# A change to a kernel

A Trainium2 kernel in raw Bass. Each change is traced through the code before it is run; then its result is given, and at the end why.

## The inputs

From the reference program:

~~~python
kernel_name = 'mk_seq_postln_d2_jaxref_r8_128fe3'
~~~

The reference program's inputs, by name, type and shape:

~~~text
L0_attn_x: float32 [16, 256, 128]
L0_attn_Wqkv: float32 [128, 384]
L0_attn_Wproj: float32 [128, 128]
L0_attn_bproj: float32 [128]
L0_attn_q_scale: float32 [8]
L0_attn_k_scale: float32 [8]
L0_ffn_gate_w: float32 [16, 128]
L0_ffn_w1: float32 [16, 128, 512]
L0_ffn_w2: float32 [16, 512, 128]
L1_attn_Wq: float32 [128, 128]
L1_attn_Wk: float32 [128, 128]
L1_attn_Wv: float32 [128, 1024]
L1_attn_Wo: float32 [1024, 128]
L1_ffn_cn_w1: float32 [128, 128]
L1_ffn_cn_b1: float32 [128]
L1_ffn_cn_w2: float32 [128, 64]
L1_ffn_cn_b2: float32 [64]
L1_ffn_cn_w3: float32 [64, 32]
L1_ffn_cn_b3: float32 [32]
L1_ffn_cn_w4: float32 [32, 1]
L1_ffn_cn_b4: float32 [1]
L1_ffn_gc_w1: float32 [128, 64]
L1_ffn_gc_b1: float32 [64]
L1_ffn_gc_w2: float32 [64, 32]
L1_ffn_gc_b2: float32 [32]
L1_ffn_gc_w3: float32 [32, 1]
L1_ffn_gc_b3: float32 [1]
L1_ffn_adaptive_range: float32 [1]
~~~

## The kernel

This version passes the check below. Parts that the changes do not touch are left out, as marked.

~~~python
from contextlib import ExitStack
import concourse.bass as bass
from concourse import mybir
FP32 = mybir.dt.float32
BF16 = mybir.dt.bfloat16
I32 = mybir.dt.int32
U32 = mybir.dt.uint32
ALU = mybir.AluOpType
ACT = mybir.ActivationFunctionType
AX = mybir.AxisListType
P = 128
B, N, C = 16, 256, 128
NB = N // P
T = B * N
H, HD = 16, 8
DV = 64
PAIRS = H // 2
QUADS = H // 4
# ... lines 19 to 21 left out
E, FF = 16, 512
CAP = int(1.25 * T / E)
CAP += CAP % 2
SLOTS = E * CAP
FC = FF // P
class Steps:
    def __init__(self, eng, sem, per_batch):
        self.eng, self.sem, self.per_batch = eng, sem, per_batch
    def batch(self, b):
        self.base, self.n = b * self.per_batch, 0
        return self
    def did(self, ins):
        ins.then_inc(self.sem, 1)
        self.n += 1
    def wait(self):
        self.eng.wait_ge(self.sem, self.base + self.n)
    def end(self):
        assert self.n == self.per_batch, (self.n, self.per_batch)
def at_least(eng, sem, value):
    if not isinstance(value, int) or value > 0:
        eng.wait_ge(sem, value)
# ... lines 43 to 45 left out
    for sem, value in waits:
        at_least(eng, sem, value)
def pipelined(eng, step, ahead, behind, total=B, unroll=2, first=0):
# ... lines 49 to 57 left out
def real(b):
    return not isinstance(b, int) or 0 <= b < B
def unrolled(step, ahead, behind):
    for b in range(-ahead, B + behind):
        step(b, b // 2, b % 2)
# ... lines 63 to 75 left out
def constants(nc, k, gate_w, q_scale, k_scale):
    with ExitStack() as ctx:
        sb = lambda name, shape, dt: ctx.enter_context(nc.sbuf_tensor(name, shape, dt))
        sem = lambda name: ctx.enter_context(nc.semaphore(name))
        iota_base = sb("iota_base", [P, E], I32)
        iota_back = sb("iota_back", [P, E], I32)
        iota_dump = sb("iota_dump", [P, T // P], I32)
# ... lines 83 to 89 stand in the diff
        @block.sync
        def _(sp):
            sp.dma_start(gate_rows[:, :], gate_w).then_inc(loaded, 16)
            sp.dma_start(k["qks"][:, :], q_scale[None, :].broadcast_to([P, HD])).then_inc(loaded, 16)
            sp.dma_start(ks[:, :], k_scale[None, :].broadcast_to([P, HD])).then_inc(loaded, 16)
        @block.gpsimd
        def _(pool):
            pool.memset(k["ident"][:, :], 0.0).then_inc(filled, 1)
            pool.memset(k["tri_bf"][:, :], 1.0).then_inc(filled, 1)
            pool.memset(k["corner"][:, :], 0.0).then_inc(filled, 1)
            pool.iota(iota_base[:, :], pattern=[[CAP, E]], base=0, channel_multiplier=0).then_inc(filled, 1)
            pool.iota(iota_back[:, :], pattern=[[-1, E]], base=E, channel_multiplier=0).then_inc(filled, 1)
            pool.iota(iota_dump[:, :], pattern=[[P, T // P]], base=SLOTS, channel_multiplier=1).then_inc(filled, 1)
# ... lines 103 to 108 left out
            for half in range(2):
                rows = k["corner"][64 * half:64 * half + 64, :].rearrange("p (a b) -> p a b", b=P)
                pool.affine_select(out=rows, in_=rows, compare_op=ALU.is_ge, fill=-1e30,
                                   base=0, pattern=[[0, 2], [-1, P]], channel_multiplier=1).then_inc(cut, 1)
        @block.tensor
# ... lines 114 to 120 stand in the diff
            s.did(dve.memset(k["ones"][:, :], 1.0))
            s.did(dve.memset(k["ones_bf"][:, :].bitcast(I32), 0x3F803F80))
# ... lines 123 to 129 stand in the diff
            s.did(dve.tensor_copy(k["slots_before"][:, :], iota_base[:, :]))
            s.did(dve.tensor_copy(k["dump"][:, :], iota_dump[:, :]))
            s.wait()
            s.did(dve.tensor_scalar(k["slots_before"][:, :], k["slots_before"][:, :], -1.0, None, ALU.add))
# ... lines 134 to 141 left out
def l0_layer(nc, k, x, Wqkv, Wproj, bproj, w1, w2, x1_d, disp_d):
    SC = 4 * N
    CHUNKS = QUADS * NB
    RING = 4
# ... lines 146 to 151 stand in the diff
        sb = lambda name, shape, dt: ctx.enter_context(nc.sbuf_tensor("l0_" + name, shape, dt))
        pb = lambda name, shape, dt: ctx.enter_context(nc.psum_tensor("l0_" + name, shape, dt))
# ... lines 154 to 161 stand in the diff
        xT = [sb(f"xT{i}", [P, N], FP32) for i in two]
        sq = sb("sq", [P, NB, 2 * C], FP32)
        ms = sb("ms", [P, G2], FP32)
# ... lines 165 to 175 left out
        att = sb("att", [P, NB * C], FP32)
        attT = sb("attT", [P, N], FP32)
        y = sb("y", [P, NB, C], FP32)
# ... lines 179 to 190 stand in the diff
        slots = sb("slots", [P, NB, E], FP32)
        choices = sb("choices", [P, NB, E], FP32)
        picked = sb("picked", [P, NB], FP32)
        above = sb("above", [P, T // P], FP32)
        apart = sb("apart", [P, NB], FP32)
        moved = sb("moved", [P, NB], FP32)
        esum = sb("esum", [P, T // P], FP32)
        prob = sb("prob", [P, T // P], FP32)
        sidx = [sb(f"sidx{i}", [P, NB], U32) for i in two]
        ps_s = [pb(f"ps_s{i}", [P, SC], FP32) for i in two]
        ps_o = pb("ps_o", [P, 2 * N], FP32)
        ps_a = [pb(f"ps_a{i}", [P, 512], FP32) for i in two]
        ps_b = pb("ps_b", [P, 512], FP32)
        w_qkv_in, w_in, cleared, w_val_set = (sem(n) for n in ("w_qkv_in", "w_in", "cleared", "w_val_set"))
        v_ones, weight_step = sem("v_ones"), sem("weight_step")
        x_in, xr_in = [sem(f"x_in{i}") for i in two], [sem(f"xr_in{i}") for i in two]
        xT_ps, xT_sb, qk_ps, sq_sb, v_ps, v_sb = (sem(n) for n in ("xT_ps", "xT_sb", "qk_ps", "sq_sb", "v_ps", "v_sb"))
        norm_step, qkT_ps, hi_sb = (sem(n) for n in ("norm_step", "qkT_ps", "hi_sb"))
        split_step, lo_sb = sem("split_step"), sem("lo_sb")
# ... lines 210 to 225 stand in the diff
        @block.sync
        def _(sp):
            sp.dma_start(w_qkv[:, :], Wqkv).then_inc(w_qkv_in, 16)
            def early_loads(b):
                if b == 0:
                    for n in range(SLOTS // (5 * P)):
                        part = disp_d[n * 5 * P:(n + 1) * 5 * P, :].rearrange("(p a) c -> p (a c)", a=5)
                        sp.dma_start(part, k["zeros"][:, :]).then_inc(disp_zero, 16)
                if b == 1:
                    for e, (w1_e, w2_e) in enumerate(zip(k["w1"], k["w2"])):
                        sp.dma_start(w1_e[:, :], w1[e]).then_inc(k["w_in"][e], 16)
                        sp.dma_start(w2_e[:, :, :], w2[e].rearrange("(f p) c -> p f c", p=P)).then_inc(k["w_in"][e], 16)
            def step(b, hb, p):
# ... lines 239 to 242 left out
                if real(b):
                    if real(b - 2):
                        sp.wait_ge(ln_step, (b - 2) * LN + 1)
                    sp.dma_start(xr[p][:, :, :], rows(x, b)).then_inc(xr_in[p], 16)
                early_loads(b)
                if real(b + 2):
# ... lines 249 to 251 left out
                    else:
                        sp.wait_ge(scores_ps, (b + 3 - RINGS) * CHUNKS)
                    sp.wait_ge(hi_sb, b + 3)
                    load_slots(sp, 0, parts[p], q_ring[i], k_ring[i], stacks_in[i])
                    sp.wait_ge(split_step, (b + 3) * SPLIT)
                    load_slots(sp, 1, parts[p], q_ring[i], k_ring[i], stacks_in[i])
                    sp.wait_ge(lo_sb, b + 3)
                    load_slots(sp, 2, parts[p], q_ring[i], k_ring[i], stacks_in[i])
# ... lines 260 to 266 stand in the diff
        def _(pe):
            ident, ident_bf = k["ident"], k["ident_bf"]
# ... lines 269 to 281 left out
            def context(b, p, c):
                j, kb = divmod(c, NB)
                t, u = divmod(j, 2)
                if c == 0:
# ... lines 286 to 288 left out
                    pe.wait_ge(v_sb, (b + 1) * V_OUT)
                pe.wait_ge(probs_sb, b * CHUNKS + c + 1)
# ... lines 291 to 296 left out
            def step(b, hb, p):
                o = 1 - p
                for c in range(CHUNKS):
                    if c < CHUNKS - 1 and real(b):
                        scores(b, p, c + 1)
                    if c == 6 and real(b + 2):
                        pe.wait_ge(norm_step, (b + 3) * NORM)
# ... lines 304 to 307 left out
                    if c == 0 and real(b + 2):
                        pe.wait_ge(x_in[p], (hb + 2) * 16)
                        if real(b + 1):
                            pe.wait_ge(split_step, (b + 1) * SPLIT + 1)
                        for j in range(NB):
                            last = pe.transpose(ps_a[0][:, j * P:(j + 1) * P], xin[p][:, j, :], ident[:, :])
                        last.then_inc(xT_ps, 1)
                    if c == 0 and real(b - 1):
                        context(b - 1, o, CHUNKS - 1)
# ... lines 317 to 329 stand in the diff
                                                    o_sb[:, t * N + q * P:t * N + (q + 1) * P], ident[:, :])
                        last.then_inc(oT_ps, 1)
                    if c > 0 and real(b):
                        context(b, p, c - 1)
                    if c == CONTEXT_AT + 1 and real(b - 1):
                        pe.wait_ge(att_step, b * ATT)
                        for j in range(NB):
# ... lines 337 to 389 stand in the diff
                act.activation(probs[c % RING][:, :], ps_s[c % 2][:, :], ACT.Exp, bias=k["minus_bound"][:, :],
                               scale=SCALE).then_inc(probs_sb, 1)
            def step(b, hb, p):
                o = 1 - p
                for c in range(CHUNKS):
                    if c == 0 and real(b + 2):
                        act.wait_ge(xT_ps, b + 3)
                        at_least(act, v_ps, b + 1)
                        act.activation(xT[p][:, :], ps_a[0][:, 0:N], ACT.Copy).then_inc(xT_sb, 1)
                    if c == 0 and real(b - 1):
                        act.wait_ge(pv_done, b * CHUNKS)
                        at_least(act, oT_ps, b - 1)
                        act.activation(o_sb[:, :], ps_o[:, :], ACT.Copy).then_inc(o_out, 1)
                    if c == 1 and real(b + 2):
                        act.wait_ge(qk_ps, b + 3)
                        if real(b + 1):
# ... lines 406 to 419 stand in the diff
                            act.wait_ge(stacks_in[b % RINGS], ring_full(b))
                        act.activation(parts[p][:, 0, :], ps_a[0][:, :], ACT.Copy).then_inc(hi_sb, 1)
                    if c < CHUNKS - 1 and real(b):
# ... lines 423 to 431 stand in the diff
                        act.wait_ge(v_ps, b + 2)
                        at_least(act, pv_done, b * CHUNKS)
# ... lines 434 to 449 stand in the diff
            over = lambda a, n: a.unsqueeze(2).broadcast_to([P, a.shape[1], n])
            each = lambda a: a.unsqueeze(1).broadcast_to([P, NB, a.shape[1]])
            def roots(b):
                s = norm
                s.wait()
                s.did(dve.tensor_scalar(nr_y[:, :].bitcast(I32), ms[:, :].bitcast(I32), -0.5, GUESS, ALU.mult, ALU.add))
# ... lines 456 to 467 left out
                s.did(dve.scalar_tensor_tensor(nr_t[:, :], nr_t[:, :], -40.0 / 3.0, nr_t[:, :], ALU.add, ALU.mult))
                s.wait()
                s.did(dve.scalar_tensor_tensor(rms[:, :], nr_t[:, :], 80.0, rms[:, :], ALU.add, ALU.mult))
            def over_rms(b):
                s = norm
                s.wait()
# ... lines 474 to 490 stand in the diff
                at_least(dve, rank_ps, b)
                s.did(dve.tensor_tensor(hot_bf[:, :, :], cand[:, :, :], over(first[:, :], E), ALU.is_equal))
                s.end()
# ... lines 494 to 503 stand in the diff
                kept_below = float((E + 1) * CAP)
                s.did(dve.tensor_tensor(choices[:, :, :], slots[:, :, :], hot_bf[:, :, :], ALU.mult))
                s.wait()
                s.did(dve.tensor_reduce(picked[:, :], choices[:, :, :], AX.X, ALU.add))
                s.wait()
                s.did(dve.scalar_tensor_tensor(above[:, cols], first[:, :], float(CAP), picked[:, :], ALU.mult, ALU.add))
                s.did(dve.tensor_tensor(apart[:, :], picked[:, :], dump[:, cols], ALU.subtract))
                s.wait()
                s.did(dve.scalar_tensor_tensor(moved[:, :], above[:, cols], kept_below, apart[:, :], ALU.is_lt, ALU.mult))
                s.did(dve.scalar_tensor_tensor(k["fetch"][:, cols], above[:, cols], kept_below, picked[:, :], ALU.is_lt, ALU.mult))
                s.wait()
                at_least(dve, sent[p], 16 * NB * hb)
# ... lines 516 to 524 stand in the diff
                s.did(dve.scalar_tensor_tensor(k["weight"][:, :], above[:, :], float((E + 1) * CAP), prob[:, :],
                                               ALU.is_lt, ALU.mult))
                s.end()
            def step(b, hb, p):
# ... lines 529 to 539 left out
                if real(b + 2):
                    s = norm.batch(b + 2)
                    dve.wait_ge(sq_sb, (b + 3) * NB)
                    s.did(dve.tensor_reduce(ms[:, :], sq[:, :, :].rearrange("p j (n w) -> p (j n) w", w=HD), AX.X, ALU.add))
                    roots(b + 2)
                if real(b - 1):
# ... lines 546 to 553 stand in the diff
                    s.wait()
                    at_least(dve, qkT_ps, b + 1)
                    for j in range(NB):
                        scale = nr_t[:, 2 * H * j:2 * H * (j + 1)].rearrange("p (s h) -> p s h", h=H // 2)
                        s.did(dve.tensor_tensor(qkn[p][:, j, :].rearrange("p (s w h) -> p s h w", s=4, h=H // 2),
                                                ps_a[j][:, 0:2 * C].rearrange("p (s h w) -> p s h w", s=4, w=HD),
# ... lines 560 to 566 left out
                if real(b - 1):
# ... lines 568 to 570 left out
                        s.did(dve.bn_stats(stats[:, j, :], y[:, j, :]))
                    s.wait()
# ... lines 573 to 580 stand in the diff
                    at_least(dve, lo_sb, b + 2)
                    s.did(dve.tensor_tensor(rest[:, :], ps_a[0][:, :], parts[p][:, 0, :], ALU.subtract))
# ... lines 583 to 605 stand in the diff
            for i in range(RINGS):
                pool.memset(k_ring[i][:, :, :].bitcast(FP32), 0.0).then_inc(cleared, 1)
# ... lines 608 to 610 left out
            for i in two:
                ones = vpad[i][:, :, :].rearrange("p j (q g w) -> p (j q) g w", q=QUADS, w=VW)[:, :, 0:8:2, HD]
                pool.memset(ones, 1.0).then_inc(v_ones, 1)
            def step(b, hb, p):
                o = 1 - p
                if real(b):
                    if b == 0:
                        pool.wait_ge(w_in, W_IN)
                    pool.wait_ge(xr_in[p], (hb + 1) * 16)
                    pool.tensor_tensor(xr[p][:, :, :], xr[p][:, :, :],
                                       b_proj[:, :].unsqueeze(1).broadcast_to([P, NB, C]), ALU.add).then_inc(xr_step, 1)
                if real(b - 1):
# ... lines 623 to 640 stand in the diff
    C2, C4 = C // 2, C // 4
    return {
        "w_qk_in": sb("w_qk_in", [P, 2 * C], FP32), "w_v": sb("w_v", [P, H * DV], FP32),
        "w_o": sb("w_o", [P, PAIRS, C], FP32),
        "sums": sb("sums", [P, QUADS, 32], FP32),
# ... lines 646 to 653 left out
def load_second_layer(pool, k, a, cleared, loaded):
# ... lines 655 to 662 left out
    for j in range(QUADS):
        pool.memset(k["sums"][:, j, j:32:QUADS], 1.0).then_inc(cleared, 1)
# ... lines 665 to 687 left out
    pool.wait_ge(cleared, 3 + QUADS)
def experts(nc, k, a, disp_d, eout_d):
    TILES = [(t, min(P, CAP - t)) for t in range(0, CAP, P)]
    FULL = CAP // P
    with ExitStack() as ctx:
        sb = lambda name, shape, dt: ctx.enter_context(nc.sbuf_tensor("ex_" + name, shape, dt))
        pb = lambda name, shape, dt: ctx.enter_context(nc.psum_tensor("ex_" + name, shape, dt))
        sem = lambda name: ctx.enter_context(nc.semaphore("ex_" + name))
# ... lines 696 to 707 left out
        w1_sb, w2_sb, w_in = k["w1"], k["w2"], k["w_in"]
        W = len(w1_sb)
        w1, w2 = a["L0_ffn_w1"], a["L0_ffn_w2"]
        real = lambda e: not isinstance(e, int) or 0 <= e < E
# ... lines 712 to 721 left out
        def _(sp):
            def step(e, he, q):
# ... lines 724 to 732 left out
                if real(e) and real(e + W):
                    wait_apart(sp, k, (y_ps, e + 1))
                    sp.dma_start(w1_sb[q][:, :], expert(w1, e + W)).then_inc(w_in[q], 16)
                    sp.dma_start(w2_sb[q][:, :, :], expert(w2, e + W).rearrange("(f p) c -> p f c", p=P)).then_inc(w_in[q], 16)
            pipelined(sp, step, 3, 0, E, W)
            for i in two:
                sp.wait_ge(ye_out[i], LOADS * E // 2)
        @block.tensor
        def _(pe):
            def step(e, he, q):
                p, o = q % 2, 1 - q % 2
                half = lambda d: (he * W + q + d) // 2 if isinstance(he, int) else he * (W // 2) + (q + d) // 2
                if real(e + 1):
                    qn = (q + 1) % W
                    pe.wait_ge(w_in[qn], ((he + (q + 1) // W) + 1) * 32)
# ... lines 748 to 771 left out
        def _(act):
            def step(e, he, q):
# ... lines 774 to 788 left out
        def _(dve):
            def step(e, he, q):
# ... lines 791 to 803 left out
def second_layer(nc, k, rden_d, x1_d, eout_d, out):
# ... lines 805 to 808 left out
    HB = GROUPS * GB
# ... lines 810 to 813 left out
    with ExitStack() as ctx:
        sb = lambda name, shape, dt: ctx.enter_context(nc.sbuf_tensor("l1_" + name, shape, dt))
        pb = lambda name, shape, dt: ctx.enter_context(nc.psum_tensor("l1_" + name, shape, dt))
        sem = lambda name: ctx.enter_context(nc.semaphore("l1_" + name))
# ... lines 818 to 825 left out
        xT = [sb(f"xT{i}", [P, N], FP32) for i in two]
# ... lines 827 to 855 left out
        v_ps, v_sb = sem("v_ps"), sem("v_sb")
# ... lines 857 to 860 left out
        x3 = k["x3"]
# ... lines 862 to 882 left out
        both, squares = sb("both", [P, 2, HB], FP32), sb("squares", [P, 2, HB], FP32)
        moments = sb("moments", [P, 2, ALL], FP32)
        mean_t, mean_sq = sb("mean_t", [P, ALL], FP32), sb("mean_sq", [P, ALL], FP32)
        var, rstd = sb("var", [P, HB], FP32), sb("rstd", [P, HB], FP32)
# ... lines 887 to 903 left out
        at = {pair: i for i, pair in enumerate(order)}
# ... lines 905 to 909 left out
        X2, X3, SPLIT, POW, V_OUT = 4 * NB, 1 + 3 * NB, 2, 2, 2 * NB
# ... lines 911 to 917 left out
        def _(sp):
# ... lines 919 to 924 left out
            def step(b):
                if real(b - 1):
# ... lines 927 to 931 left out
                    for u in two:
                        sp.dma_start(rrep[u * DV:(u + 1) * DV, :, :, :],
                                     src[u, :, 0:QUADS, :].unsqueeze(0).broadcast_to([DV, 2, QUADS, N])).then_inc(rrep_in, 16)
# ... lines 935 to 937 left out
                if real(b + 2):
# ... lines 939 to 942 left out
                    sp.wait_ge(split_step, (b + 3) * SPLIT)
# ... lines 944 to 956 left out
        def _(pe):
            ident, ident_bf = k["ident"], k["ident_bf"]
# ... lines 959 to 973 left out
            def values_of(b, n):
                if real(b):
# ... lines 976 to 978 left out
                    else:
                        pe.wait_ge(v_sb, b * V_OUT + n)
                    pe.matmul(ps_v[:, :], xT[b % 2][:, j * P:(j + 1) * P],
                              w_v[:, half * 512:(half + 1) * 512], start=True, stop=True).then_inc(v_ps, 1)
# ... lines 983 to 1006 left out
            def maxima_by_head(b, half):
                if real(b):
                    pe.wait_ge(combined, b * 2 + half + 1)
                    if half == 0:
                        if real(b + 1):
                            pe.wait_ge(split_step, (b + 1) * SPLIT + 1)
                        else:
                            pe.wait_ge(split_step, b * SPLIT + 1)
# ... lines 1015 to 1034 left out
            def context(b, c):
                if real(b):
                    if c == 0:
                        pe.wait_ge(v_sb, (b + 1) * V_OUT)
# ... lines 1039 to 1061 left out
            def project(b, j):
                if real(b):
                    if j == 0:
                        pe.wait_ge(v_sb, min(b + 3, B) * V_OUT)
                        if b < B - 1:
                            pe.wait_ge(divided, (b + 1) * QUADS)
                    for i in range(PAIRS):
                        if j == 0 and b == B - 1 and i % 2 == 0:
                            pe.wait_ge(divided, b * QUADS + i // 2 + 1)
# ... lines 1071 to 1074 left out
            def step(b):
# ... lines 1076 to 1125 left out
            def layer1(n, g):
                pe.wait_ge(x3T_sb, at[n, g] + 1)
# ... lines 1128 to 1132 left out
                pe.matmul(ps_1[at[n, g] % 2], w1[:, :], x3T[g][:, :], start=True, stop=True).then_inc(h1_ps, 1)
            def layer2(n, i):
                pe.wait_ge(h1_sb, at[n, 2 * i + 1] + 1)
                if n == 0 and i == 1:
                    pe.wait_ge(ctx_sb, B * QUADS)
# ... lines 1138 to 1259 left out
        def _(act):
            def exponential(b, c):
                if real(b):
                    act.wait_ge(key_ps, b * PRE + c + 1)
                    at_least(act, sum_ps, b * QUADS + c // 2 - P_RING // 2 + 1)
                    act.activation(probs[c % P_RING][:, :, 0:N + P], by_key[:, :, 0:N + P], ACT.Exp, scale=SCALE).then_inc(p_sb, 1)
            def x_out(b):
                if real(b):
                    act.wait_ge(xT_ps, b + 1)
                    at_least(act, v_ps, (b - 1) * V_OUT)
                    act.activation(xT[b % 2][:, :], ps_m[:, 0:N], ACT.Copy).then_inc(xT_sb, 1)
            def high_part(b):
                if real(b):
# ... lines 1273 to 1275 left out
                    act.activation(parts[b % 2][:, 0, :], ps_m[:, :], ACT.Copy).then_inc(hi_sb, 1)
            def values_out(b, n):
                if real(b):
                    j, half = divmod(n, 2)
                    act.wait_ge(v_ps, b * V_OUT + n + 1)
                    if n == 0:
                        at_least(act, ctx_ps, (b - 1) * QUADS)
                    act.activation(values[b % 2][:, j, half * 512:(half + 1) * 512], ps_v[:, :], ACT.Copy).then_inc(v_sb, 1)
            def context_out(b, j):
                if real(b):
                    act.wait_ge(ctx_ps, b * QUADS + j + 1)
                    at_least(act, wo_ps, b - 1)
                    act.activation(ctxs[b % 2][:, 2 * j:2 * j + 2, :], ps_c[:, :, :], ACT.Copy).then_inc(ctx_sb, 1)
# ... lines 1289 to 1293 left out
            def step(b):
# ... lines 1295 to 1346 left out
            def scale_last(s, g, blocks):
                for j in blocks:
                    t = s * HB + g * GB + j
                    last = act.activation(result[:, t, :], x3[:, t, :], ACT.Identity,
                                          bias=shift[:, t:t + 1], scale=factors[:, 0, t:t + 1])
# ... lines 1352 to 1439 left out
        def _(dve):
# ... lines 1441 to 1456 left out
            def add_expert(b):
                if real(b):
# ... lines 1459 to 1462 left out
                    for j in range(NB):
                        col = b * NB + j
# ... lines 1465 to 1515 left out
            def step(b):
# ... lines 1517 to 1708 left out
        def _(pool):
# ... lines 1710 to 1714 left out
                    pool.tensor_tensor(rstd, veps[:, :], k["minus_half"][:, 0:NB], ALU.pow).then_inc(pow_sem, 1)
# ... lines 1716 to 1721 left out
            def gather(b):
                if real(b):
# ... lines 1724 to 1727 left out
                    for j in range(NB):
                        pool.indirect_dma_start(out=eg[b % 2][:, j, :], out_offset=None, in_=eout_d,
                                                in_offset=bass.IndirectOffsetOnAxis(ap=index[:, j:j + 1], axis=0))\
# ... lines 1731 to 1735 left out
            def step(b):
# ... lines 1737 to 1793 left out
def program(nc, a, out, debug=None):
    x = a["L0_attn_x"].rearrange("b n c -> (b n) c")
    scratch = lambda name, shape, dt: nc.dram_tensor(name, shape, dt, kind="Internal").ap()
    x1_d = scratch("x1_d", [T, C], FP32) if not debug else debug["x1"]
    disp_d = scratch("disp_d", [SLOTS + T, C], FP32)
    eout_d = scratch("eout_d", [SLOTS, C], FP32) if not debug else debug["eout"]
    rden_d = scratch("rden_d", [2, P, N], FP32)
    with ExitStack() as ctx:
        sb = lambda name, shape, dt: ctx.enter_context(nc.sbuf_tensor(name, shape, dt))
        k = {
            "ident": sb("ident", [P, P], FP32), "ident_bf": sb("ident_bf", [P, P], BF16),
            "tri_bf": sb("tri_bf", [P, P], BF16), "ones_bf": sb("ones_bf", [P, P], BF16),
            "ones": sb("ones", [P, P], FP32), "corner": sb("corner", [P, 2 * P], BF16),
            "zeros": sb("zeros", [P, 5 * C], FP32), "minus_half": sb("minus_half", [P, 4], FP32),
            "backwards": sb("backwards", [P, E], FP32), "gate_T": sb("gate_T", [P, E], FP32),
# ... lines 1809 to 1812 left out
            "w_in": [ctx.enter_context(nc.semaphore(f"expert_in{i}")) for i in range(4)],
            "constants_set": ctx.enter_context(nc.semaphore("constants_set")),
# ... lines 1815 to 1818 left out
            "x3": sb("x3", [P, T // P, C], FP32),
# ... lines 1820 to 1849 left out
~~~

## The check

Each version is built for the chip and then run in the instruction-level simulator with its race detector on. The run must end, and the outputs must be finite and agree with the reference within bounds. A version can fail by a data race, a semaphore race, a deadlock, NaN or inf, wrong values, a read of memory that it has not written, or a refusal by the build. The simulator fills memory that was never written with NaN and refuses most reads of bytes that still belong to an earlier tile. The race detector takes semaphore waits and drains, with what follows from them, as order. Queue order serves between TensorE's matmuls and transposes, except in the row-tile case below; on another engine it does not order a compute instruction's write after an earlier compute instruction's read, whatever the distance. It also counts as data races, when nothing orders them, two engines on one PSUM bank and 32-partition quadrant, reads included; two matmuls from different row tiles of one tiling mode into one bank and quadrant; and two Pool instructions in which different Q7 cores both read or both write the same 16 partitions, the cores being counted from each operand's start partition. A wait on an engine's compute instruction covers its earlier compute instructions. Most reads of SBUF or PSUM bytes last written under another tensor's name are refused, padding included.

## Change 1, to the kernel above

~~~diff
--- before.py
+++ after.py
@@ -83,7 +83,7 @@
         gate_rows = sb("gate_rows", [E, C], FP32)
         ks = sb("ks_rep", [P, HD], FP32)
         small = sb("bound_parts", [P, 4], FP32)
-        gps = ctx.enter_context(nc.psum_tensor("gate_ps", [P, E], FP32))
+        gps = ctx.enter_context(nc.psum_tensor("gate_ps", [P, 2 * E], FP32))
         filled, cut, loaded = sem("filled"), sem("cut"), sem("loaded")
         gate_turned, step = sem("gate_turned"), sem("const_step")
         block = ctx.enter_context(nc.Block())
@@ -114,7 +114,9 @@
         def _(pe):
             pe.wait_ge(loaded, 48)
             pe.wait_ge(cut, 1)
-            pe.transpose(gps[:, :], gate_rows[:, :], k["ident"][0:E, 0:E]).then_inc(gate_turned, 1)
+            pe.transpose(gps[:, 0:E], gate_rows[:, :], k["ident"][0:E, 0:E]).then_inc(gate_turned, 1)
+            pe.wait_ge(step, 5)
+            pe.matmul(gps[:, E:2 * E], k["ones"][:, :], k["gate_T"][:, :], start=True, stop=True).then_inc(gate_turned, 1)
         @block.vector
         def _(dve):
             s = Steps(dve, step, 99).batch(0)
@@ -123,7 +125,9 @@
             s.did(dve.memset(k["minus_half"][:, :], -0.5))
             s.did(dve.memset(k["zeros"][:, :], 0.0))
             dve.wait_ge(gate_turned, 1)
-            s.did(dve.tensor_copy(k["gate_T"][:, :], gps[:, :]))
+            s.did(dve.tensor_copy(k["gate_T"][:, :], gps[:, 0:E]))
+            dve.wait_ge(gate_turned, 2)
+            s.did(dve.scalar_tensor_tensor(k["gate_T"][:, :], gps[:, E:2 * E], -1.0 / C, k["gate_T"][:, :], ALU.mult, ALU.add))
             dve.wait_ge(cut, 4)
             s.did(dve.tensor_copy(k["ident_bf"][:, :], k["ident"][:, :]))
             s.did(dve.tensor_copy(k["backwards"][:, :], iota_back[:, :]))
@@ -146,6 +150,7 @@
     VW = 2 * HD
     VQ = 8 * VW + VW
     G2 = NB * H * 2
+    VG = C + E
     def v_first(j):
         return VQ * j - VW * (j % 2)
     with ExitStack() as ctx:
@@ -154,8 +159,10 @@
         sem = lambda name: ctx.enter_context(nc.semaphore("l0_" + name))
         two = range(2)
         w_qkv = sb("w_qkv", [P, 3 * C], FP32)
-        w_val = sb("w_val", [P, C], FP32)
-        w_proj = sb("w_proj", [P, C], FP32)
+        w_val = sb("w_val", [P, VG], FP32)
+        w_proj = sb("w_proj", [P, VG], FP32)
+        b_col = sb("b_col", [P, 1], FP32)
+        gate_bias = sb("gate_bias", [P, E], FP32)
         b_proj = sb("b_proj", [P, C], FP32)
         xin = [sb(f"xin{i}", [P, NB, C], FP32) for i in two]
         xr = [sb(f"xr{i}", [P, NB, C], FP32) for i in two]
@@ -179,12 +186,12 @@
         stats = sb("stats", [P, NB, 6], FP32)
         mv = sb("mv", [P, NB, 2], FP32)
         veps = sb("veps", [P, NB], FP32)
-        rstd = sb("rstd", [P, NB], FP32)
+        rstd = sb("rstd", [P, T // P], FP32)
         x1 = [sb(f"x1_{i}", [P, NB, C], FP32) for i in two]
-        x1T = sb("x1T", [P, N], FP32)
+        of_x = [sb(f"of_x{i}", [P, NB, E], FP32) for i in range(4)]
+        logits = sb("logits", [P, NB, E], FP32)
         top = sb("top", [P, NB], FP32)
-        below = sb("below", [P, NB, E], FP32)
-        ex = k["x3"][:, 0:T // P * E // C, :].rearrange("p a b -> p (a b)").rearrange("p (n e) -> p n e", e=E)
+        below = k["x3"][:, 0:T // P * E // C, :].rearrange("p a b -> p (a b)").rearrange("p (n e) -> p n e", e=E)
         cand = sb("cand", [P, NB, E], FP32)
         first = sb("first", [P, NB], FP32)
         hot_bf = sb("hot_bf", [P, NB, E], BF16)
@@ -210,16 +217,17 @@
         stacks_in = [sem(f"stacks_in{i}") for i in range(RINGS)]
         scores_ps, probs_sb, pv_done, o_out = (sem(n) for n in ("scores_ps", "probs_sb", "pv_done", "o_out"))
         oT_ps, att_step, attT_ps, attT_sb, proj_ps = (sem(n) for n in ("oT_ps", "att_step", "attT_ps", "attT_sb", "proj_ps"))
-        xr_step, ln_step, pow_step, x1T_ps, x1T_sb = (sem(n) for n in ("xr_step", "ln_step", "pow_step", "x1T_ps", "x1T_sb"))
-        logit_ps, gate_step, exp_sb, rank_ps, rank_step = (sem(n) for n in ("logit_ps", "gate_step", "exp_sb", "rank_ps", "rank_step"))
+        xr_step, ln_step, pow_step, of_x_set = (sem(n) for n in ("xr_step", "ln_step", "pow_step", "of_x_set"))
+        gate_step, exp_sb, rank_ps, rank_step = (sem(n) for n in ("gate_step", "exp_sb", "rank_ps", "rank_step"))
+        fold_ps, fold_sb = sem("fold_ps"), sem("fold_sb")
         disp_zero = sem("disp_zero")
         x1_out, sent = [sem(f"x1_out{i}") for i in two], [sem(f"sent{i}") for i in two]
         block = ctx.enter_context(nc.Block())
-        NORM, SPLIT, ATT, LN, POW, GATE, RANK = 11 + 2 * NB, 2, 2, 1 + 2 * NB + NB, 2, 5, 9
-        CONTEXT_AT, GATES_AT = 1, 4
+        NORM, SPLIT, ATT, LN, POW, GATE, RANK = 11 + 2 * NB, 2, 2, 1 + 2 * NB + NB, 2, 6, 9
+        CONTEXT_AT = 1
         STATS = 1 + 2 * NB
         V_OUT = NB
-        W_IN = 16 * (1 + 2 * 4)
+        W_IN = 16 * (2 + 2 * 4)
         ring_full = lambda b: (b // RINGS + 1) * 16 * SLOT_LOADS
         def rows(dram, b):
             return dram[b * N:(b + 1) * N, :].rearrange("(j p) c -> p j c", p=P)
@@ -260,7 +268,7 @@
                 if real(b - 1):
                     sp.wait_ge(ln_step, b * LN)
                     sp.dma_start(rows(x1_d, b - 1), x1[o][:, :, :]).then_inc(x1_out[o], 16)
-            unrolled(step, 3, 2)
+            unrolled(step, 3, 1)
             for i in two:
                 sp.wait_ge(x1_out[i], 16 * B // 2)
         @block.tensor
@@ -317,13 +325,23 @@
                     if c == 0 and real(b + 2):
                         pe.wait_ge(xT_sb, b + 3)
                         at_least(pe, v_sb, (b + 1) * V_OUT)
+                        at_least(pe, of_x_set, b + 1)
                         for j in range(NB):
                             last = pe.matmul(ps_a[j][:, 0:2 * C], xT[p][:, j * P:(j + 1) * P], w_qkv[:, 0:2 * C],
                                              start=True, stop=True)
                         last.then_inc(qk_ps, 1)
+                        if b == -2:
+                            pe.wait_ge(w_in, W_IN)
+                            pe.transpose(ps_b[:, 0:P], w_proj[:, 0:C], ident[:, :]).then_inc(fold_ps, 1)
+                            pe.wait_ge(fold_sb, 2)
+                            pe.matmul(ps_b[:, 0:E], attT[:, 0:P], k["gate_T"][:, :], start=True, stop=True)
+                            pe.matmul(ps_b[:, E:2 * E], attT[:, P:2 * P], k["gate_T"][:, :], start=True, stop=True)\
+                              .then_inc(fold_ps, 1)
                     if c == CONTEXT_AT and real(b - 1):
                         pe.wait_ge(o_out, b)
-                        at_least(pe, rank_step, (b - 3) * RANK + 2)
+                        if b == 1:
+                            pe.wait_ge(fold_sb, 4)
+                        at_least(pe, rank_step, (b - 2) * RANK + 2)
                         for q in range(NB):
                             for t in range(2):
                                 last = pe.transpose(ps_b[:, (2 * q + t) * P:(2 * q + t + 1) * P],
@@ -337,53 +355,39 @@
                             last = pe.transpose(ps_b[:, j * P:(j + 1) * P], att[:, j * C:(j + 1) * C], ident[:, :])
                         last.then_inc(attT_ps, 1)
                     if c == CONTEXT_AT + 2 and real(b - 1):
-                        if b == 1:
-                            pe.wait_ge(w_in, W_IN)
                         pe.wait_ge(attT_sb, b)
                         for j in range(NB):
-                            last = pe.matmul(ps_b[:, j * C:(j + 1) * C], attT[:, j * P:(j + 1) * P], w_proj[:, :],
+                            last = pe.matmul(ps_b[:, j * VG:(j + 1) * VG], attT[:, j * P:(j + 1) * P], w_proj[:, :],
                                              start=True, stop=True)
                         last.then_inc(proj_ps, 1)
-                    if c == GATES_AT and real(b - 2):
-                        pe.wait_ge(ln_step, (b - 1) * LN + (1 if real(b - 1) else 0))
-                        if not real(b - 1):
-                            pe.wait_ge(rank_step, (b - 3) * RANK + 2)
-                        for j in range(NB):
-                            last = pe.transpose(ps_b[:, j * P:(j + 1) * P], x1[p][:, j, :], ident[:, :])
-                        last.then_inc(x1T_ps, 1)
-                    if c == GATES_AT + 1 and real(b - 2):
-                        pe.wait_ge(x1T_sb, b - 1)
-                        for j in range(NB):
-                            last = pe.matmul(ps_b[:, j * E:(j + 1) * E], x1T[:, j * P:(j + 1) * P], k["gate_T"][:, :],
-                                             start=True, stop=True)
-                        last.then_inc(logit_ps, 1)
                     if c == CHUNKS - 1 and real(b + 1):
                         scores(b + 1, o, 0)
                         if b == -1:
-                            pe.wait_ge(w_val_set, 1)
+                            pe.wait_ge(w_val_set, 2)
                         at_least(pe, norm_step, (b + 3 if real(b + 2) else B) * NORM)
                         for j in range(NB):
-                            last = pe.matmul(ps_a[1][:, j * C:(j + 1) * C], xT[o][:, j * P:(j + 1) * P],
+                            last = pe.matmul(ps_a[1][:, j * VG:(j + 1) * VG], xT[o][:, j * P:(j + 1) * P],
                                              w_val[:, :], start=True, stop=True)
                         last.then_inc(v_ps, 1)
-                    if c == CHUNKS - 1 and real(b - 2):
-                        pe.wait_ge(gate_step, (b - 1) * GATE)
-                        at = lambda n: ps_b[:, (2 + n) * E:(3 + n) * E]
+                    if c == CHUNKS - 1 and real(b - 1):
+                        pe.wait_ge(gate_step, b * GATE)
+                        at = lambda n: ps_b[:, NB * VG + n * E:NB * VG + (n + 1) * E]
                         pe.matmul(at(0), k["tri_bf"][:, :], hot_bf[:, 0, :], start=True, stop=True)
                         pe.matmul(at(1), k["ones_bf"][:, :], hot_bf[:, 0, :], start=True, stop=False)
                         pe.matmul(at(1), k["tri_bf"][:, :], hot_bf[:, 1, :], start=False, stop=True)
                         pe.matmul(at(2), k["ones_bf"][:, :], hot_bf[:, 0, :], start=True, stop=False)
                         pe.matmul(at(2), k["ones_bf"][:, :], hot_bf[:, 1, :], start=False, stop=True)\
                           .then_inc(rank_ps, 1)
-            unrolled(step, 2, 2)
+            unrolled(step, 2, 1)
         @block.scalar
         def _(act):
             act.dma_start(b_proj[:, :], bproj[None, :].broadcast_to([P, C])).then_inc(w_in, 16)
+            act.dma_start(b_col[:, :], bproj.unsqueeze(1)).then_inc(w_in, 16)
             rows_of = Wproj.rearrange("(r t u e c) n -> t r e u c n", r=2, t=2, u=2, c=HD)
             for t in two:
                 for g in range(4):
                     first_row = 64 * t + 16 * g
-                    act.dma_start(w_proj[first_row:first_row + 16, :], rows_of[t, g // 2, g % 2]).then_inc(w_in, 16)
+                    act.dma_start(w_proj[first_row:first_row + 16, 0:C], rows_of[t, g // 2, g % 2]).then_inc(w_in, 16)
             def exponentials(b, c):
                 act.wait_ge(scores_ps, b * CHUNKS + c + 1)
                 at_least(act, pv_done, b * CHUNKS + c + 1 - RING)
@@ -406,14 +410,18 @@
                             act.wait_ge(norm_step, (b + 1) * NORM + 1)
                         for j in range(NB):
                             act.activation(sq[:, j, :], ps_a[j][:, 0:2 * C], ACT.Square).then_inc(sq_sb, 1)
+                        if b == -2:
+                            act.wait_ge(w_in, W_IN)
+                            act.activation(attT[:, P:2 * P], k["zeros"][:, 0:P], ACT.Identity, bias=b_col[:, :]).then_inc(fold_sb, 1)
+                            act.wait_ge(fold_ps, 1)
+                            act.activation(attT[:, 0:P], ps_b[:, 0:P], ACT.Copy).then_inc(fold_sb, 1)
+                            act.wait_ge(fold_ps, 2)
+                            act.activation(w_proj[:, C:VG], ps_b[:, 0:E], ACT.Copy).then_inc(fold_sb, 1)
+                            act.activation(gate_bias[:, :], ps_b[:, E:2 * E], ACT.Copy).then_inc(fold_sb, 1)
                     if c == CONTEXT_AT + 1 and real(b - 1):
                         act.wait_ge(attT_ps, b)
                         at_least(act, proj_ps, b - 1)
                         act.activation(attT[:, :], ps_b[:, 0:N], ACT.Copy).then_inc(attT_sb, 1)
-                    if c == GATES_AT and real(b - 2):
-                        act.wait_ge(x1T_ps, b - 1)
-                        at_least(act, logit_ps, b - 2)
-                        act.activation(x1T[:, :], ps_b[:, 0:N], ACT.Copy).then_inc(x1T_sb, 1)
                     if c == 6 and real(b + 2):
                         act.wait_ge(qkT_ps, b + 3)
                         if real(b):
@@ -423,9 +431,6 @@
                         exponentials(b, c + 1)
                     if c == CHUNKS - 1 and real(b + 1):
                         exponentials(b + 1, 0)
-                    if c == CHUNKS - 1 and real(b - 2):
-                        act.wait_ge(gate_step, (b - 2) * GATE + 2)
-                        act.activation(ex[:, (b - 2) * NB:(b - 1) * NB, :], below[:, :, :], ACT.Exp).then_inc(exp_sb, 1)
                     if c == CHUNKS - 1 and real(b + 1):
                         if b == -1:
                             act.wait_ge(v_ones, 4)
@@ -434,16 +439,19 @@
                         for j in range(NB):
                             dst = vpad[o][:, j, :].rearrange("p (q g w) -> p q g w", q=QUADS, w=VW)
                             act.activation(dst[:, :, 0:8:2, 0:HD],
-                                           ps_a[1][:, j * C:(j + 1) * C].rearrange("p (q g w) -> p q g w", q=QUADS, w=HD),
+                                           ps_a[1][:, j * VG:j * VG + C].rearrange("p (q g w) -> p q g w", q=QUADS, w=HD),
                                            ACT.Copy).then_inc(v_sb, 1)
-            unrolled(step, 2, 2)
+            unrolled(step, 2, 1)
+            act.wait_ge(weight_step, 1)
+            act.activation(below, below, ACT.Exp).then_inc(exp_sb, 1)
         @block.vector
         def _(dve):
             for i in range(RINGS):
                 dve.memset(q_ring[i][:, :, :].bitcast(FP32), 0.0).then_inc(cleared, 1)
             dve.wait_ge(w_qkv_in, 16)
-            dve.tensor_copy(w_val[:, :].rearrange("p (q r w) -> p q r w", q=QUADS, r=2),
+            dve.tensor_copy(w_val[:, 0:C].rearrange("p (q r w) -> p q r w", q=QUADS, r=2),
                             w_qkv[:, 2 * C:3 * C].rearrange("p (r q w) -> p q r w", q=QUADS, r=2)).then_inc(w_val_set, 1)
+            dve.tensor_copy(w_val[:, C:VG], k["gate_T"][:, :]).then_inc(w_val_set, 1)
             before, dump = k["slots_before"], k["dump"]
             norm, split, attn = Steps(dve, norm_step, NORM), Steps(dve, split_step, SPLIT), Steps(dve, att_step, ATT)
             ln, gate, route = Steps(dve, ln_step, LN), Steps(dve, gate_step, GATE), Steps(dve, rank_step, RANK)
@@ -474,17 +482,27 @@
                 s.did(dve.tensor_scalar(rms[:, :], rms[:, :], -3.0 / 256.0 * HD ** -0.5, EPS_RMS, ALU.mult, ALU.add))
                 s.wait()
                 s.did(dve.reciprocal(nr_t[:, :], rms[:, :]))
+            def of_input(b):
+                at_least(dve, gate_step, (b - 3) * GATE)
+                if b == 0:
+                    dve.wait_ge(fold_sb, 4)
+                dve.wait_ge(v_ps, b + 1)
+                dve.tensor_tensor(of_x[b % 4][:, :, :], ps_a[1][:, 0:NB * VG].rearrange("p (j c) -> p j c", c=VG)[:, :, C:VG],
+                                  each(gate_bias[:, :]), ALU.add).then_inc(of_x_set, 1)
+            def all_logits(b):
+                s = gate.batch(b)
+                dve.wait_ge(of_x_set, b + 1)
+                s.did(dve.tensor_tensor(logits[:, :, :], ps_b[:, 0:NB * VG].rearrange("p (j c) -> p j c", c=VG)[:, :, C:VG],
+                                        of_x[b % 4][:, :, :], ALU.add))
             def gates(b):
-                s = gate.batch(b)
-                dve.wait_ge(logit_ps, b + 1)
-                lg = ps_b[:, 0:NB * E].rearrange("p (j e) -> p j e", j=NB)
-                s.did(dve.tensor_reduce(top[:, :], lg, AX.X, ALU.max))
-                s.wait()
-                at_least(dve, exp_sb, b)
-                s.did(dve.tensor_tensor(below[:, :, :], lg, over(top[:, :], E), ALU.subtract))
-                s.wait()
-                s.did(dve.scalar_tensor_tensor(cand[:, :, :], below[:, :, :], 0.0, each(k["backwards"][:, :]),
-                                               ALU.is_ge, ALU.mult))
+                s = gate
+                s.wait()
+                s.did(dve.tensor_reduce(top[:, :], logits[:, :, :], AX.X, ALU.max))
+                s.wait()
+                here = below[:, b * NB:(b + 1) * NB, :]
+                s.did(dve.tensor_tensor(here, logits[:, :, :], over(top[:, :], E), ALU.subtract))
+                s.wait()
+                s.did(dve.scalar_tensor_tensor(cand[:, :, :], here, 0.0, each(k["backwards"][:, :]), ALU.is_ge, ALU.mult))
                 s.wait()
                 s.did(dve.tensor_reduce(first[:, :], cand[:, :, :], AX.X, ALU.max))
                 s.wait()
@@ -494,10 +512,10 @@
             def ranks(b):
                 s = route.batch(b)
                 dve.wait_ge(rank_ps, b + 1)
-                s.did(dve.tensor_tensor(slots[:, :, :], ps_b[:, 2 * E:4 * E].rearrange("p (j e) -> p j e", j=NB),
+                s.did(dve.tensor_tensor(slots[:, :, :], ps_b[:, NB * VG:NB * VG + 2 * E].rearrange("p (j e) -> p j e", j=NB),
                                         each(before[:, :]), ALU.add))
                 s.wait()
-                s.did(dve.tensor_tensor(before[:, :], ps_b[:, 4 * E:5 * E], before[:, :], ALU.add))
+                s.did(dve.tensor_tensor(before[:, :], ps_b[:, NB * VG + 2 * E:NB * VG + 3 * E], before[:, :], ALU.add))
             def routes(b, hb, p):
                 s = route
                 cols = slice(b * NB, (b + 1) * NB)
@@ -516,9 +534,11 @@
                 s.did(dve.tensor_tensor(sidx[p][:, :], moved[:, :], dump[:, cols], ALU.add))
                 s.end()
             def weights():
-                s = Steps(dve, weight_step, 3).batch(0)
-                dve.wait_ge(exp_sb, B)
-                s.did(dve.tensor_reduce(esum[:, :], ex, AX.X, ALU.add))
+                s = Steps(dve, weight_step, 4).batch(0)
+                dve.wait_ge(pow_step, B * POW)
+                s.did(dve.tensor_tensor(below, below, over(rstd[:, :], E), ALU.mult))
+                dve.wait_ge(exp_sb, 1)
+                s.did(dve.tensor_reduce(esum[:, :], below, AX.X, ALU.add))
                 s.wait()
                 s.did(dve.reciprocal(prob[:, :], esum[:, :]))
                 s.wait()
@@ -546,8 +566,9 @@
                     s = ln.batch(b - 1)
                     dve.wait_ge(proj_ps, b)
                     dve.wait_ge(xr_step, b)
-                    s.did(dve.tensor_tensor(y[:, :, :], ps_b[:, 0:NB * C].rearrange("p (j c) -> p j c", j=NB),
+                    s.did(dve.tensor_tensor(y[:, :, :], ps_b[:, 0:NB * VG].rearrange("p (j c) -> p j c", c=VG)[:, :, 0:C],
                                             xr[o][:, :, :], ALU.add))
+                    all_logits(b - 1)
                 if real(b + 2):
                     over_rms(b + 2)
                     s = norm
@@ -573,8 +594,8 @@
                     at_least(dve, pow_step, (b - 1) * POW)
                     for j in range(NB):
                         s.did(dve.bn_aggr(mv[:, j, :], stats[:, j, :]))
-                if real(b - 2):
-                    gates(b - 2)
+                if real(b - 1):
+                    gates(b - 1)
                 if real(b + 2):
                     s = split.batch(b + 2)
                     dve.wait_ge(hi_sb, b + 3)
@@ -583,23 +604,25 @@
                     s.wait()
                     s.did(dve.tensor_copy(parts[p][:, 1, :], rest[:, :]))
                     s.end()
-                if real(b - 2) and real(b):
-                    ranks(b - 2)
-                    routes(b - 2, hb - 1, p)
+                if real(b + 1):
+                    of_input(b + 1)
+                if real(b - 1) and real(b):
+                    ranks(b - 1)
+                    routes(b - 1, (b - 1) // 2, o)
                 if real(b - 1):
                     s = ln
                     dve.wait_ge(pow_step, b * POW)
                     at_least(dve, x1_out[o], 16 * (hb - 1 + p))
                     at_least(dve, sent[o], 16 * NB * (hb - 1 + p))
-                    at_least(dve, x1T_ps, b - 2)
                     for j in range(NB):
-                        s.did(dve.tensor_scalar(x1[o][:, j, :], y[:, j, :], mv[:, j, 0:1], rstd[:, j:j + 1],
+                        col = (b - 1) * NB + j
+                        s.did(dve.tensor_scalar(x1[o][:, j, :], y[:, j, :], mv[:, j, 0:1], rstd[:, col:col + 1],
                                                 ALU.subtract, ALU.mult))
                     s.end()
-                if real(b - 2) and not real(b):
-                    ranks(b - 2)
-                    routes(b - 2, hb - 1, p)
-            unrolled(step, 2, 2)
+                if real(b - 1) and not real(b):
+                    ranks(b - 1)
+                    routes(b - 1, (b - 1) // 2, o)
+            unrolled(step, 2, 1)
             weights()
         @block.gpsimd
         def _(pool):
@@ -623,18 +646,19 @@
                     at_least(pool, ln_step, (b - 1) * LN + STATS)
                     pool.tensor_scalar(veps[:, :], mv[:, :, 1], EPS_LN, None, ALU.add).then_inc(pow_step, 1)
                     pool.wait_ge(pow_step, (b - 1) * POW + 1)
-                    pool.tensor_tensor(rstd[:, :], veps[:, :], k["minus_half"][:, 0:NB], ALU.pow).then_inc(pow_step, 1)
+                    pool.tensor_tensor(rstd[:, (b - 1) * NB:b * NB], veps[:, :], k["minus_half"][:, 0:NB], ALU.pow).then_inc(pow_step, 1)
                 if real(b + 2):
                     pool.wait_ge(split_step, (b + 3) * SPLIT)
                     pool.tensor_tensor(parts[p][:, 2, :], rest[:, :], parts[p][:, 1, :], ALU.subtract).then_inc(lo_sb, 1)
-                if real(b - 2):
-                    if b == 2:
+                if real(b - 1):
+                    if b == 1:
                         pool.wait_ge(disp_zero, 16 * (SLOTS // (5 * P)))
-                    at_least(pool, rank_step, (b - 1) * RANK)
+                    pool.wait_ge(ln_step, b * LN)
+                    pool.wait_ge(rank_step, b * RANK)
                     for j in range(NB):
-                        pool.indirect_dma_start(out=disp_d, out_offset=bass.IndirectOffsetOnAxis(ap=sidx[p][:, j:j + 1], axis=0),
-                                                in_=x1[p][:, j, :], in_offset=None).then_inc(sent[p], 16)
-            unrolled(step, 2, 2)
+                        pool.indirect_dma_start(out=disp_d, out_offset=bass.IndirectOffsetOnAxis(ap=sidx[o][:, j:j + 1], axis=0),
+                                                in_=x1[o][:, j, :], in_offset=None).then_inc(sent[o], 16)
+            unrolled(step, 2, 1)
             for i in two:
                 pool.wait_ge(sent[i], 16 * NB * B // 2)
 def second_layer_weights(sb):
~~~

### Trace

1. The hunks, in order.
- Constants: `gps` widens to [P, 32]. PE adds a wait `step` 5 and a `ones` x `gate_T` matmul. DVE subtracts the column mean from `gate_T` after `gate_turned` 2.
- `VG` = 144. `w_val` and `w_proj` widen to VG. New: `b_col`, `gate_bias`, `of_x[0..3]`, `logits`. `rstd` becomes [P, 32], `x1T` goes, `below` moves into `x3`.
- Semaphores: `of_x_set`, `fold_ps`, `fold_sb` come; `x1T_ps`, `x1T_sb`, `logit_ps` go. GATE = 6, W_IN = 160. Loops end one step earlier.
- PE: wait on `of_x_set`; fold block in `ps_b` at b = -2; projection and values at stride VG; gate transposes and matmuls removed; rank matmuls at `ps_b` columns 288..335.
- ACT: `b_col` load, fold copies, value copy at stride VG, one final Exp.
- DVE: `w_val[:, C:VG]`, `of_input` (reads `ps_a[1]`), `all_logits` (reads `ps_b`), gates, ranks and routes moved to b-1, `weights` with 4 steps.
- Pool: `rstd` columns; scatter moved to b-1.

2. Constants. The printed DVE steps are `ones` 1, `ones_bf` 2, `minus_half` 3, `zeros` 4, the `gate_T` copy 5. So `pe.wait_ge(step, 5)` orders the matmul after the writes of `ones` and `gate_T` and after DVE's read of the `gps` bank. Does the in-place update race its own copy or the matmul's read? `dve.wait_ge(gate_turned, 2)` follows the matmul, which follows step 5, so both are ordered. The instruction has one PSUM input, which is legal. Lines 134 to 141 are left out.

3. Arithmetic. Logits of the normalised row are rstd·(y − mean)·G = rstd·y·Gc, with Gc the column-centred gate. With y = att·Wproj + x + b, the three terms come from `w_proj[:, C:VG]`, `w_val[:, C:VG]` and `gate_bias`. rstd is positive, so the argmax is unchanged, and `weights` multiplies `below` by `rstd` before the Exp. The algebra agrees.

4. Fold block at b = -2. ACT issues 1 + 1 + 8 = 10 DMAs, giving 160 = W_IN. The chain runs as follows.
- PE transposes `w_proj[:, 0:C]` into `ps_b[:, 0:128]` (`fold_ps` 1).
- ACT writes `attT[:, 128:256]` (`fold_sb` 1), waits `fold_ps` 1, copies `ps_b` (`fold_sb` 2).
- PE waits 2 and runs two single matmuls into columns 0..15 and 16..31; neither accumulates.
- ACT waits `fold_ps` 2 and copies both (`fold_sb` 3, 4).
ACT reaches this after `qk_ps` 1, which PE raises before the fold, so no cycle forms. The removed `w_in` wait at b == 1 is replaced by the one at b = -2. The next `ps_b` write, at b = 1, waits `fold_sb` 4, which also covers `w_proj[:, C:VG]`.

5. `ps_b` in the loop. The projection takes 2·144 = 288 columns and the ranks end at 336, within 512. GATE counts `all_logits`, top, below, cand, first, `hot_bf` = 6. PE's rank matmuls at step b wait `gate_step` b·6, the end of batch b−1. That covers DVE's reads of the bank by `all_logits` and by the earlier `y` add. The removed block carried waits on `ln_step`, `rank_step`, `x1T_sb`. The context transposes now wait `rank_step` (b−2)·9+2: b = 2 gives 2 (ranks(0), DVE step 1), b = 8 gives 56, b = 16 gives 128 (ranks(14), DVE step 15). Each is raised in the previous step and needs only `rank_ps` from PE's previous step.

6. PE writes into `ps_a[1]`. The values matmul at step b waits `norm_step` and raises `v_ps` to b+2. The next qk matmul, at step b+1, waits `v_sb` (b+2)·2 and `of_x_set` b+2. `of_input(b+1)` raises exactly that in DVE step b: step −1 gives 1, step 12 gives 14 for PE's last qk step, 13. PE's writes are ordered against both readers.

7. Readers of `ps_a[1]`. The tensor is [128, 512] fp32, one 2 KiB bank on all quadrants. After `v_ps` there are now two readers.
- ACT, step b, c = 7: `act.wait_ge(v_ps, b + 2)`, then copies of `ps_a[1][:, j * VG:j * VG + C]`, raising `v_sb`.
- DVE, step b: `of_input(b + 1)` with `dve.wait_ge(v_ps, b + 2)`, then a read of columns 128..143 and 272..287, raising `of_x_set`.
Is either ordered after the other? Take step −1.
- DVE waits `gate_step` −18 (skipped), `fold_sb` 4 (ACT step −2) and `v_ps` 1. Its latest printed earlier wait on ACT is `hi_sb` 2, raised at c == 6, before the value copies. No printed DVE line waits on `v_sb`.
- ACT waits `qkT_ps` 2, `scores_ps` 1, `v_ones`, `v_ps` 1 and `pv_done` (skipped). It never waits on `of_x_set`. That semaphore is new, so every wait on it stands in the diff, and they belong to PE's next step and to DVE.
- PE raises `v_ps` 1 without depending on either read.
Both reads therefore hang on the same increment with nothing between them. The Trainium skill, page "PSUM — Partial Sum Buffer", states that ScalarE and VectorE on one bank and quadrant collide, read against read and at disjoint columns too. The check counts this as a data race. It recurs on every step from −1 to 14.

8. New SBUF tiles on DVE. `of_x[b % 4]` was last read by `all_logits(b-4)`; `gate_step` (b−3)·6 is the end of that batch, so b = 4 waits 6. `all_logits(b)` waits `of_x_set` b+1 before reading. Its write of `logits` follows the `s.wait()` after the subtraction of the previous batch. `gate_bias` is read after `fold_sb` 4. `w_val` is fully written at `w_val_set` 2, which PE waits for at b = −1.

9. Dispatch. `routes(b-1)` waits `sent[o]` 32·((b−1)//2) before rewriting `sidx[o]`: batch 2 waits 32, the two scatters of batch 0. Pool waits `ln_step` b·7 and `rank_step` b·9, so `x1[o]` and `sidx[o]` are complete. Does Pool block DVE? `pow_step` and `lo_sb` of step b are raised before those waits, so DVE reaches the end of its step. The dropped `x1T_ps` wait guarded a reader that no longer exists. Steps run to b = 16, so batch 15 is stored and scattered.

10. Tail. `below` is 4·128 = 512 = 32·16 elements, written slice by slice under the name `x3`. `weights` waits `pow_step` 32, by which all `rstd` columns are written. ACT waits `weight_step` 1, DVE waits `exp_sb` 1, and the step count is multiply, reduce, reciprocal, weight = 4. SBUF growth is about 1 KiB against the 1 KiB of `x1T` freed; PSUM sizes in the layer are unchanged.

11. Weighing. The constants and the fold, which run earlier, close on printed waits, and the printed lines show no illegal operand, cycle or unwritten read. The one open item is step 7: ACT and DVE read the bank of `ps_a[1]` with no semaphore path between them, whichever runs first. The forecast is a data race, a PSUM bank conflict first met at step −1.

Verdict before the run: it fails with a data race (chance of passing: 5 in 100).

### Result

The version failed with a data race.

~~~text
PsumBankConflict: PSUM bank conflict (core 0): Activation READ(l0_ps_a1) and the earlier DVE READ(l0_ps_a1) both use PSUM bank 6, partitions 0-31, and nothing orders them: the earlier instruction is DVE instruction #54 and engine Activation is only synchronized with DVE instructions through #51.
Prior Instruction I-3170 : DVE TensorTensor wait:S[l0_v_ps]>=1 out=[dt.float32@l0_of_x0_set:[[32, 128], [1, 32]]] in=[dt.float32@l0_ps_a1_set+128:[[512, 128], [144, 2], [1, 16]], dt.float32@l0_gate_bias_set:[[16, 128], [0, 2], [1, 16]]] op=AluOpType.add  update:S[l0_of_x_set]++1
Current Instruction I-2420 : ACT Activation wait:S[l0_v_ps]>=1 out=[dt.float32@l0_vpad0_set:[[1152, 128], [144, 4], [32, 4], [1, 8]]] in=[dt.float32@l0_ps_a1_set:[[512, 128], [1, 128]], 0, 1, 0] func=ActivationFunctionType.Copy  update:S[l0_v_sb]++1
~~~

## Trying a fix

Step 7 found this pair. DVE I-3170 is `of_input(0)` reading offset 128 of `ps_a[1]`; Activation I-2420 is the first value copy. Both wait only for `l0_v_ps` 1 on bank 6, and Activation's knowledge of DVE stops at #51, before #54. DVE must wait for `v_sb`.

~~~diff
--- before.py
+++ after.py
@@ -488,4 +488,5 @@
                     dve.wait_ge(fold_sb, 4)
                 dve.wait_ge(v_ps, b + 1)
+                dve.wait_ge(v_sb, (b + 1) * V_OUT)
                 dve.tensor_tensor(of_x[b % 4][:, :, :], ps_a[1][:, 0:NB * VG].rearrange("p (j c) -> p j c", c=VG)[:, :, C:VG],
                                   each(gate_bias[:, :]), ALU.add).then_inc(of_x_set, 1)
~~~

Batch 0 waits `v_sb` 2 and batch 15 waits 32, so both ACT copies precede each DVE read. ACT's copies depend on norm and split steps issued before `of_input`, so no cycle shows. At PE step 14, which has no qk matmul, `rank_step` 110 already covers `of_input(14)`. Left-out waits, and expert choices near ties under the folded arithmetic, remain the risk; a pass is likely. Chance of passing: 83 in 100.

The patched version passed the check.

The run confirms the order and shows no second fault in the simulator; the patched version was not run on a chip. The patch cures the fault and gives up the overlap of DVE's gate read, and of its later work in that step, with ScalarE's value copies. The kept `v_ps` wait is now implied. The wait for `l0_v_ps` 1 is the one that the message prints for each; before it DVE also waits `fold_sb` 4 and ScalarE `v_ones` 4, and neither orders the pair. "DVE must wait" is too strong: a wait by ScalarE on `of_x_set` before its copies would order the pair as well.

## Why change 1 failed

The rule comes from the check's text and from the Trainium skill, "PSUM — Partial Sum Buffer": two engines on one bank and quadrant collide, reads at disjoint columns included. In the passing kernel ScalarE made the same value copy, at stride `C`, but no printed DVE read hung on the values matmul, and DVE's read for `qkn` was closed by PE's `norm_step` wait before that matmul. On a chip, overlapping reads raise a collision error and mostly return wrong data, by that page.

The trace in hindsight. Step 7 decided it and holds: both readers, the shared increment, the columns and the bank rule are as the message reports.

Its "No printed DVE line waits on `v_sb`" covered printed lines only; the message settles that no omitted line ordered this pair. The trace left open which engine reads first; in this run DVE did. Step 6 followed PE's next write only through the qk matmul, which ends at step 13; the values matmul of step 14 rests on `rank_step`, as the forecast of the try works out.

To carry over. When a change gives an engine a further access to a PSUM bank, here by packing extra columns into a matmul's tile, list every TensorE, ScalarE and VectorE access to the same bank and 32-partition quadrant, and find an order by waits or drains for each two of different engines. Both waiting on the matmul's own semaphore orders neither against the other, even at disjoint columns.
